# A change to a kernel

A Trainium2 kernel in raw Bass. Each change is traced through the code before it is run; then its result is given, and at the end why.

## The inputs

From the reference program:

~~~python
kernel_name = 'mk_decoder_postln_d1_seqx_r8_4dee4f'
~~~

The reference program's inputs, by name, type and shape:

~~~text
x: float32 [16, 56, 128]
ctx_768: float32 [16, 1500, 96]
L0_attn_in_proj_w: float32 [128, 288]
L0_attn_conv_w: float32 [4, 1, 288]
L0_attn_conv_b: float32 [288]
L0_attn_theta: float32 [1, 1, 32, 4, 4]
L0_attn_decay_slopes: float32 [28]
L0_attn_anchor_slopes: float32 [4]
L0_attn_score_scale: float32 [32]
L0_attn_deriv_logits: float32 [3]
L0_attn_norm_scale: float32 [32]
L0_attn_W_re: float32 [16, 4]
L0_attn_W_im: float32 [16, 4]
L0_attn_out_proj_w: float32 [128, 128]
L0_xattn_Wq: float32 [128, 128]
L0_xattn_bq: float32 [128]
L0_xattn_Wk: float32 [96, 128]
L0_xattn_bk: float32 [128]
L0_xattn_Wv: float32 [96, 128]
L0_xattn_bv: float32 [128]
L0_ffn_Wr: float32 [8, 128]
L0_ffn_br: float32 [8]
L0_ffn_W1: float32 [8, 512, 128]
L0_ffn_b1: float32 [8, 512]
L0_ffn_W2: float32 [8, 128, 512]
L0_ffn_b2: float32 [8, 128]
L0_ffn_gamma: float32 [128]
L0_ffn_beta: float32 [128]
~~~

## The kernel

This version passes the check below. Parts that the changes do not touch are left out, as marked.

~~~python
from contextlib import ExitStack
from math import log, pi, sqrt
import numpy as np
import concourse.bass as bass
from concourse import mybir
ALU = mybir.AluOpType
ACT = mybir.ActivationFunctionType
AX = mybir.AxisListType
F32 = mybir.dt.float32
F16 = mybir.dt.float16
U32 = mybir.dt.uint32
B, L, D = 16, 56, 128
K, H, M = 32, 4, 4
TAPS = 4
SK, DC = 1500, 96
E, F = 8, 512
T = B * L
HALVES = 2
HB = B // HALVES
HW = HB * L
PAIRS = B // 2
PT = 2 * L
PPH = PAIRS // HALVES
GAP = 64
GT = GAP + L
KP, KC = 125, 12
SN = 500
SB = SK // SN
FC = F // 128
HT = 128
WS = 16.0
# ... lines 32 to 40 stand in the diff
    at, n = {}, 0
    for name, width in names:
# ... lines 43 to 45 left out
class Own:
    def __init__(self, eng, sem):
        self.eng, self.sem, self.base, self.n = eng, sem, 0, 0
    def turn(self, base):
        self.base, self.n = base, 0
    def mark(self, ins):
        ins.then_inc(self.sem, 1)
        self.n += 1
        return self.base + self.n
    def need(self, value):
        self.eng.wait_ge(self.sem, value)
def decoder_kernel(nc, x_T, x_tok, ctx, ctx_T, first, conv_w, small, w_1, w_2, out):
    with ExitStack() as stack:
        def sb(name, shape, dt=F32):
            return stack.enter_context(nc.sbuf_tensor(name, shape, dt))
        def sem(name):
            return stack.enter_context(nc.semaphore(name))
        bank = stack.enter_context(nc.psum_tensor("bank", [128, 8, 512], F32))
        at1, n1 = places(FIRST)
# ... lines 65 to 76 stand in the diff
        time_w = sb("time_w", [128, L])
        reset = sb("reset", [128, M * HW])
        cst = sb("cst", [128, 4])
        sp = sb("sp", [128, 4])
# ... lines 81 to 108 stand in the diff
        qk_sb = sb("qk_sb", [DC + 1, PT])
        neg_max = sb("neg_max", [128, 1])
        u_sb = sb("u_sb", [GT, DC + 1])
        uT_sb = sb("uT_sb", [DC + 1, PT])
        rden = sb("rden", [PT, 1])
        res = sb("res", [PT, D])
        x2_now = sb("x2_now", [PT, D])
        stat = sb("stat", [PT, PAIRS, 6])
        mv = sb("mv", [PT, PAIRS, 2])
# ... lines 118 to 134 stand in the diff
        top = sb("top", [PT, PAIRS, 8])
        topi = sb("topi", [PT, PAIRS, 8], U32)
        topf = sb("topf", [PT, PAIRS, 2])
        tsm = sb("tsm", [PT, 6, PAIRS])
        rw = sb("rw", [PT, PAIRS, E])
        rws = sb("rws", [PT, PAIRS, E])
# ... lines 141 to 148 stand in the diff
        s_ctxT = [sem(f"ctxT_loaded_{s}") for s in range(2)]
        s_w = [sem(f"expert_weights_loaded_{s}") for s in range(4)]
        s_zero = sem("pads_set")
        s_cst = sem("constants_set")
# ... lines 153 to 159 stand in the diff
        s_sd = sem("small_dve")
        s_gate = sem("gate_read")
        s_phase = sem("phase_reduced")
        s_trig = sem("sines_done")
        s_turns = sem("whole_turns_done")
        s_poly = sem("weighted_polynomial_done")
        s_im = sem("sin_terms_done")
        s_sum = sem("sums_done")
        s_sq = sem("squares_done")
        s_blk = sem("group_weights_ready")
        s_y = sem("y_done")
# ... lines 171 to 179 left out
        s_x1T = sem("x1T_ready")
        own_v, own_a, own_g = sem("vector_own"), sem("scalar_own"), sem("gpsimd_own")
# ... lines 182 to 195 left out
        m_pad = sem("hidden_pads_set")
        mo_v = sem("vector_experts_own")
# ... lines 198 to 211 stand in the diff
                for j in range(2):
                    sp_.dma_start(ctxT_slot[0:DC, s, j, :], ctx_T[2 * i + j]).then_inc(s_ctxT[s], 16)
            def ctx_rows(i, s):
                for j in range(2):
                    sp_.dma_start(ctx_slot[:, s, j, :, 0:DC],
                                  ctx[2 * i + j]).then_inc(s_ctx[s], 16)
            def load_w(which, e, s):
                src = (w_1, w_2)[which][e]
                sp_.dma_start(w_raw[:, s, which, :], src).then_inc(s_w[2 * which + s], 16)
# ... lines 221 to 226 left out
            with sp_.Fori(0, PAIRS // 2 - 1) as t:
                for s in range(2):
                    sp_.wait_ge(a_s, 2 * t + s + 1)
                    ctx_pair(2 * t + s + 2, s)
                    sp_.wait_ge(a_pv, 2 * t + s + 1)
                    ctx_rows(2 * t + s + 2, s)
            with sp_.Fori(0, E // 2 - 1) as t:
                for s in range(2):
                    for which in range(2):
                        sp_.wait_ge(m_wl, 4 * t + 2 * s + 1 + which)
                        load_w(which, 2 * t + s + 2, s)
            for half in range(HALVES):
                w = slice(half * PPH, (half + 1) * PPH)
                sp_.wait_ge(f_out, half + 1)
                sp_.dma_start(out.rearrange("(i p) d -> p i d", p=PT)[:, w, :], x1[:, w, :]).then_inc(s_store, 16)
# ... lines 242 to 268 stand in the diff
                        j = n * M + m
# ... lines 270 to 287 stand in the diff
            def query_keys(i):
                pe.wait_ge(a_qsb, i + 1)
                pe.matmul(bank[0:DC + 1, 7, 128:128 + PT], par("w_k"), q_sb[:], start=True, stop=True).then_inc(a_qk, 1)
            def scores(i, s, turn):
                pe.wait_ge(a_qksb, i + 1)
                pe.wait_ge(s_ctxT[s], turn)
                for j, rows in ((0, GAP), (1, L)):
                    for n in range(SB):
                        mm = pe.matmul(bank[j * GAP:j * GAP + rows, n, 0:SN], qk_sb[:, j * L:j * L + rows],
                                       ctxT_slot[:, s, j, n * SN:(n + 1) * SN], start=True, stop=True)
                mm.then_inc(a_s, 1)
            def turn_weights(i):
                pe.wait_ge(a_exp, i + 1)
                for c in range(KC):
                    mm = pe.transpose(bank[0:KP, 3 + c // 4, (c % 4) * GT:(c % 4 + 1) * GT],
                                      exp_sb[:, c * KP:(c + 1) * KP], ident[0:GT, 0:GT])
                    if c % 4 == 3:
                        mm.then_inc(a_t, 1)
            def context_sum(i, s, turn, after_first):
# ... lines 307 to 310 left out
                for j, rows in ((0, GAP), (1, L)):
                    for c in range(KC):
                        mm = pe.matmul(bank[j * GAP:j * GAP + rows, 6, 0:DC + 1],
                                       expT_sb[:, c, j * GAP:j * GAP + rows], ctx_slot[:, s, j, c, :],
                                       start=(c == 0), stop=(c == KC - 1))
                mm.then_inc(a_pv, 1)
            def turn_sum(i):
                pe.wait_ge(a_u, i + 1)
                pe.transpose(bank[0:DC + 1, 7, 256:256 + GT], u_sb[:], ident[0:GT, 0:GT]).then_inc(a_ut, 1)
            def values(i):
                pe.wait_ge(a_utsb, i + 1)
                pe.matmul(bank[0:PT, 6, 128:128 + D + 1], uT_sb[:], w_v[:], start=True, stop=True).then_inc(a_r, 1)
            def turn_x2(i):
                pe.wait_ge(a_x2, i + 1)
                pe.transpose(bank[:, 7, 384:384 + PT], x2_now[:], ident[0:PT, 0:PT]).then_inc(a_x2t, 1)
            def attend_turn(i, s, ctx_now, ctxT_next, first=False, last=False):
# ... lines 327 to 333 left out
                if not first:
# ... lines 335 to 337 left out
                if not last:
                    if not first:
                        pe.wait_ge(a_utsb, i)
                    query_keys(i + 1)
                if not first:
                    values(i - 1)
                if not last:
# ... lines 345 to 355 stand in the diff
                attend_turn(2 * t + 2, 0, 32 * t + 32, 32 * t + 64)
            attend_turn(PAIRS - 1, 1, 16 * PAIRS, None, last=True)
# ... lines 358 to 362 left out
            def hidden(e, s, first=False):
                pe.wait_ge(m_wl, 2 * e + 1)
                for f in range(FC):
                    fs = slice(f * 128, (f + 1) * 128)
                    if not (first and f < 2):
                        pe.wait_ge(m_relu, 8 * e + 2 * f - 2)
                    for n, (w, x) in enumerate(((w1h, x2h), (w1h, x2l), (w1l, x2h))):
                        for c in range(HALVES):
                            mm = pe.matmul(bank[:, 2 * (f % 2) + c, 0:HW], w[:, s, fs],
                                           x[:, c * HW:(c + 1) * HW], start=(n == 0), stop=(n == 2))
                            if n == 2:
                                mm.then_inc(m_l1, 1)
            def outs(e, s):
                pe.wait_ge(m_wl, 2 * e + 2)
                pe.wait_ge(m_hl, 8 * e + 8)
                for half in range(HALVES):
                    pe.wait_ge(m_acc, 2 * e + 1 + half)
                    for j in range(PPH):
                        for f in range(FC):
                            for n, (h_, w_) in enumerate(((hh, w2h), (hh, w2l), (hl, w2h))):
                                mm = pe.matmul(bank[:, 4 + 2 * s + half, j * D:(j + 1) * D],
                                               h_[:, s, f, half * PPH + j, :], w_[:, s, f, :],
                                               start=(f == 0 and n == 0), stop=(f == FC - 1 and n == 2))
                    mm.then_inc(m_l2, 1)
            pe.wait_ge(a_x2T, PAIRS + 1)
            for i in range(PAIRS):
                mm = pe.matmul(bank[0:PT, 4, i * E:(i + 1) * E], x2T[:, i * PT:(i + 1) * PT], par("w_r"),
                               start=True, stop=True)
            mm.then_inc(m_log, 1)
# ... lines 392 to 394 left out
            for i in range(PAIRS):
                mm = pe.transpose(bank[0:E, 4 + i // PPH, (i % PPH) * PT:(i % PPH + 1) * PT], rw[:, i, :],
                                  ident[0:PT, 0:PT])
            mm.then_inc(m_rt, 1)
            pe.wait_ge(m_rwT, 1)
            for i in range(PAIRS):
                mm = pe.matmul(bank[0:PT, 6 + i // PPH, (i % PPH) * D:(i % PPH + 1) * D],
                               rwT[:, i * PT:(i + 1) * PT], par("b_2", E), start=True, stop=True)
            mm.then_inc(m_l2, 2)
# ... lines 404 to 412 left out
        def _(act):
            own = Own(act, own_a)
            act.preload_act_table_set("natural_log_exp_and_others")
            act.wait_ge(s_sd, 1)
            nc.scalar.activation(sp[:, 1:2], sp[:, 0:1], ACT.Exp, scale=-1.0).then_inc(s_sp, 1)
            nc.scalar.activation(dsm[:, 4:7], dsm[:, 0:3], ACT.Exp).then_inc(s_sp, 1)
            act.wait_ge(s_sp, 1)
            act.wait_ge(s_cst, 1)
            nc.scalar.activation(sp[:, 2:3], sp[:, 1:2], ACT.Ln, bias=cst[:, C_ONE:C_ONE + 1]).then_inc(s_sp, 1)
# ... lines 422 to 451 stand in the diff
                    if c:
                        act.wait_ge(s_ss, c)
                    w = slice(n * M * HW, (n + 1) * M * HW)
                    nc.scalar.activation(squares[:, w], sums[:, w], ACT.Square).then_inc(s_sq, 1)
            def factor(c):
                act.wait_ge(s_v, c + 1)
                a = own.mark(nc.scalar.activation(sc[:, c, :], sc[:, c, :], ACT.Ln, scale=2.0 ** -V_DOWN))
                own.need(a)
                nc.scalar.activation(sc[:, c, :], sc[:, c, :], ACT.Exp, scale=-0.5,
                                     bias=cst[:, C_FACTOR:C_FACTOR + 1]).then_inc(s_f, 1)
            def inv_std(own_, var, tmp, to, done):
# ... lines 463 to 483 stand in the diff
                nc.scalar.activation(q_sb[:], bank[:, 7, 0:PT], ACT.Identity, bias=qbias[:],
                                     scale=1.0 / sqrt(D)).then_inc(a_qsb, 1)
            def attend_turn(i, first=False, last=False):
                act.wait_ge(a_max, i + 1)
                nc.scalar.activation(exp_sb.rearrange("q (n k) -> q n k", n=SB), bank[0:GT, 0:SB, 0:SN], ACT.Exp,
                                     bias=neg_max[0:GT, :]).then_inc(a_exp, 1)
# ... lines 490 to 492 left out
                nc.scalar.copy(expT_sb[:, 0:4, :], bank[0:KP, 3, 0:4 * GT].rearrange("p (c q) -> p c q", c=4)
                               ).then_inc(a_et, 1)
                if not first:
                    after_sum(i - 1)
            def after_sum(i):
                act.wait_ge(a_ut, i + 1)
                nc.scalar.copy(uT_sb[:].rearrange("d (j l) -> d j l", j=2),
                               bank[0:DC + 1, 7, 256:256 + 2 * GAP].rearrange("d (j l) -> d j l", j=2)[:, :, 0:L]
                               ).then_inc(a_utsb, 1)
                act.wait_ge(a_res, i + 1)
# ... lines 503 to 508 stand in the diff
                attend_turn(2 * t + 1)
                attend_turn(2 * t + 2)
# ... lines 511 to 513 left out
            def relu(e, s, first=False):
                nc.scalar.copy(b1_now[:, s, :], b1_at(e)).then_inc(m_b1, 1)
                for f in range(FC):
                    for c in range(HALVES):
# ... lines 518 to 523 left out
                        nc.scalar.activation(hh[:, s, f, c * PPH:(c + 1) * PPH, 0:PT], bank[:, g % 4, 0:HW]
                                             .rearrange("p (j t) -> p j t", j=PPH), ACT.Relu, scale=1.0 / WS,
                                             bias=b1_now[:, s, f:f + 1])
                        if not (first and g < 4):
                            act.wait_ge(m_hl, 8 * e + g - 3)
                        nc.scalar.activation(hid[:, g % 4, :], bank[:, g % 4, 0:HW], ACT.Relu, scale=1.0 / WS,
                                             bias=b1_now[:, s, f:f + 1]).then_inc(m_relu, 1)
# ... lines 531 to 534 left out
            nc.scalar.activation(tsm[:, 1, :], tsm[:, 0, :], ACT.Exp).then_inc(m_e, 1)
            relu(0, 0, first=True)
            act.wait_ge(m_rt, 1)
            nc.scalar.copy(rwT[:].rearrange("e (h t) -> e h t", h=2), bank[0:E, 4:6, 0:HW]).then_inc(m_rwT, 1)
# ... lines 539 to 547 left out
        def _(dve):
# ... lines 549 to 551 left out
            ones = own.mark(V.memset(w_v[:, D:D + 1], 0.0))
            V.memset(cst[:, C_EPS:C_EPS + 1], LN_EPS)
            V.memset(cst[:, C_HALFPI:C_HALFPI + 1], pi / 2)
            V.memset(cst[:, C_FACTOR:C_FACTOR + 1], -0.5 * V_DOWN * log(2.0) - log(2.0))
            V.memset(cst[:, C_ONE:C_ONE + 1], 1.0).then_inc(s_cst, 1)
# ... lines 557 to 567 stand in the diff
            V.tensor_scalar(dsm[:, 0:3], par("deriv"), dsm[:, 3:4], None, ALU.subtract).then_inc(s_sd, 1)
            own.mark(V.tensor_scalar(theta_t[:], par("theta"), 1.0 / (2 * pi), None, ALU.mult))
            dve.wait_ge(s_sp, 3)
            a = own.mark(V.scalar_tensor_tensor(sp[:, 3:4], par("slope"), 0.0, sp[:, 2:3], ALU.max, ALU.add))
# ... lines 572 to 585 stand in the diff
            own.need(a)
            for j in range(2 * M):
                ins = V.tensor_tensor(w_blk[:, j, :].rearrange("p (k h) -> p k h", k=K),
                                      w_rin[:, j, :].unsqueeze(1).broadcast_to([128, K, H]),
# ... lines 590 to 631 stand in the diff
                a = own.mark(V.tensor_scalar(sc[:, c, :], sums[:, 2 * W:2 * W + HW], 1e-4, sqrt(LN_EPS),
                                             ALU.max, ALU.mult))
                own.need(a)
                return own.mark(V.tensor_tensor(sc[:, c, :], sc[:, c, :], sc[:, c, :], ALU.mult))
            def split(which, e, s, turn, own_):
                raw = w_raw[:, s, which, :]
                high, low = ((w1h[:, s, :], w1l[:, s, :]),
                             (w2h[:, s].rearrange("p f d -> p (f d)"), w2l[:, s].rearrange("p f d -> p (f d)")))[which]
                dve.wait_ge(s_w[2 * which + s], turn)
# ... lines 641 to 669 stand in the diff
                                             .rearrange("p (j d) -> p j d", j=PPH), xtok[:, w, :], ALU.add))
                own.need(a)
                for j in range(c * PPH, (c + 1) * PPH):
                    a = own.mark(V.bn_stats(stat[:, j, :], x1[:, j, :]))
                own.need(a)
# ... lines 675 to 686 stand in the diff
                dve.wait_ge(a_qk, i + 1)
                V.tensor_copy(qk_sb[:], bank[0:DC + 1, 7, 128:128 + PT]).then_inc(a_qksb, 1)
            def maximum(i):
                dve.wait_ge(a_s, i + 1)
                V.tensor_reduce(neg_max[0:GT, :], bank[0:GT, 0:SB, 0:SN], AX.XY, ALU.max,
                                negate=True).then_inc(a_max, 1)
            def x2T_copy(i):
                dve.wait_ge(a_x2t, i + 1)
                V.tensor_copy(x2T[:, bass.ds(i * PT, PT)], bank[:, 7, 384:384 + PT]).then_inc(a_x2T, 1)
            def sum_copy(i):
                dve.wait_ge(a_pv, i + 1)
                V.tensor_copy(u_sb[:], bank[0:GT, 6, 0:DC + 1]).then_inc(a_u, 1)
# ... lines 699 to 703 left out
            def attended(i, second):
# ... lines 705 to 718 left out
                V.tensor_scalar(x2_now[:], res[:], mv[:, 0, 0:1], rstd[:, 0:1], ALU.subtract,
                                ALU.mult).then_inc(a_x2, 1)
            def attend_turn(i, first=False, second=False, last=False):
                maximum(i)
                if not first and not second:
                    x2T_copy(i - 2)
                if not first:
                    sum_copy(i - 1)
                turned_copy(i)
                if not last:
                    query_keys(i + 1)
# ... lines 730 to 735 stand in the diff
                loop.turn(6 * t - 3)
# ... lines 737 to 745 left out
            def hidden_low(e, s):
                for f in range(FC):
                    for c in range(HALVES):
# ... lines 749 to 751 left out
                        V.tensor_tensor(hl[:, s, f, w, 0:PT], hid[:, g % 4, :].rearrange("p (j t) -> p j t", j=PPH),
                                        hh[:, s, f, w, 0:PT], ALU.subtract).then_inc(m_hl, 1)
            def add_outs(e, s):
                for half in range(HALVES):
                    dve.wait_ge(m_l2, 2 * e + half + 3)
                    dve.wait_ge(m_acc, 2 * e + half + 3)
                    for j in range(PPH):
                        i = half * PPH + j
                        wt = rws[:, i, bass.ds(e, 1)]
                        ins = V.scalar_tensor_tensor(acc[:, i, :], bank[0:PT, 4 + 2 * s + half, j * D:(j + 1) * D],
                                                     wt, acc[:, i, :], ALU.mult, ALU.add)
                    ins.then_inc(m_acc, 1)
# ... lines 764 to 773 left out
            V.tensor_tensor(tsm[:, 0, :], top[:, :, 1], top[:, :, 0], ALU.subtract).then_inc(m_e, 1)
# ... lines 775 to 793 left out
            V.tensor_scalar(rws[:], rw[:], 1.0 / WS, None, ALU.mult).then_inc(m_rw, 1)
            hidden_low(0, 0)
            dve.wait_ge(m_l2, 2)
            for half in range(HALVES):
                w = slice(half * PPH, (half + 1) * PPH)
                ins = V.tensor_tensor(acc[:, w, :], bank[0:PT, 6 + half, :].rearrange("p (j d) -> p j d", j=PPH),
                                      x2[:, w, :], ALU.add)
            ins.then_inc(m_acc, 4)
# ... lines 802 to 818 left out
            for n in range(2):
                for half in range(HALVES):
# ... lines 821 to 825 left out
                    for j in range(half * PPH, (half + 1) * PPH):
                        ins = V.bn_aggr(mv[:, j, :], stat[:, j, :])
                    ins.then_inc(f_var, 1)
                for half in range(HALVES):
# ... lines 830 to 832 left out
                    for j in range(half * PPH, (half + 1) * PPH):
                        ins = V.tensor_scalar(to[:, j, :], acc[:, j, :], mv[:, j, 0:1], rstd[:, j:j + 1],
                                              ALU.subtract, ALU.mult)
                    if n:
                        ins.then_inc(f_out, 1)
# ... lines 838 to 845 left out
                    a = own.mark(V.tensor_tensor(acc[:, w, :], acc[:, w, :], x2b[:, w, :], ALU.add))
                    own.need(a)
        @block.gpsimd
        def _(pool):
            own = Own(pool, own_g)
            G = nc.gpsimd
            G.memset(xpad[:, :, 0:TAPS - 1], 0.0).then_inc(s_zero, 1)
            for s in range(2):
                a = own.mark(G.memset(ctx_slot[:, s, :, :, DC:DC + 1], 1.0))
            own.need(a)
            G.memset(ctxT_slot[DC:DC + 1], 1.0).then_inc(s_ones, 1)
# ... lines 857 to 878 stand in the diff
                pool.wait_ge(a_x2, i + 1)
                G.tensor_copy(x2[:, bass.ds(i, 1), :].rearrange("p i d -> p (i d)"), x2_now[:]).then_inc(a_x2s, 1)
                pool.wait_ge(a_x2T, i + 2)
                xs = bass.ds(i * PT, PT)
                a = loop.mark(G.tensor_copy(x2h[:, xs], x2T[:, xs]))
                loop.need(a)
                G.tensor_tensor(x2l[:, xs], x2T[:, xs], x2h[:, xs], ALU.subtract).then_inc(a_x2s, 1)
            with pool.Fori(0, PAIRS) as i:
# ... lines 887 to 893 stand in the diff
    return nc
def kernel(x, ctx_768, L0_attn_in_proj_w, L0_attn_conv_w, L0_attn_conv_b, L0_attn_theta, L0_attn_decay_slopes,
# ... lines 896 to 901 left out
    def f32(a):
        return np.asarray(a)
    def rows(a):
        return np.broadcast_to(f32(a).reshape(1, -1), (128, f32(a).size))
    def pad(a):
        a = f32(a)
        return np.concatenate([a, np.zeros((128 - a.shape[0], a.shape[1]), a.dtype)])
    x = f32(x)
    w_in, cw, cb = f32(L0_attn_in_proj_w), f32(L0_attn_conv_w).reshape(TAPS, -1), f32(L0_attn_conv_b).reshape(1, -1)
    w_in, cw, cb = (np.concatenate([a[:, :2 * D], np.repeat(a[:, 2 * D:], H, axis=1)], axis=1) for a in (w_in, cw, cb))
    group = np.arange(128) // H
    pos = np.arange(L)
    dist = np.where((np.arange(128) < H * (K - 4))[:, None], (L - 1 - pos)[None], pos[None]).astype(np.float32)
# ... lines 915 to 920 stand in the diff
        "score_scale": np.repeat(f32(L0_attn_score_scale), H)[:, None],
        "deriv": rows(L0_attn_deriv_logits),
        "norm_scale": np.tile(ns, (K, 1)),
        "w_ri": np.tile(w_ri.reshape(H, 2 * M * H), (K, 1)),
        "group_mask": (group[:, None] == group[None]).astype(np.float32),
        "ident": np.eye(128, dtype=np.float32),
        "w_out": f32(L0_attn_out_proj_w),
        "w_q": f32(L0_xattn_Wq),
        "b_q": f32(L0_xattn_bq)[:, None],
        "w_k": np.concatenate([f32(L0_xattn_Wk), f32(L0_xattn_bk)[None]]).T,
        "w_v": pad(np.concatenate([f32(L0_xattn_Wv), f32(L0_xattn_bv)[None]])),
        "w_r": f32(L0_ffn_Wr).T,
        "b_r": rows(L0_ffn_br),
        "gamma": rows(L0_ffn_gamma),
        "beta": rows(L0_ffn_beta),
        "b_1": f32(L0_ffn_b1).reshape(E * FC, 128).T,
        "b_2": pad(L0_ffn_b2),
        "iota": rows(np.arange(E, dtype=np.float32)),
    }
    ctx = f32(ctx_768)
    arrays = {
        "x_T": x.reshape(T, D).T,
# ... lines 943 to 950 stand in the diff
    }
    arrays = {name: np.ascontiguousarray(a) for name, a in arrays.items()}
# ... lines 953 to 955 left out
    out = nc.dram_tensor("out", (T, D), F32, kind="ExternalOutput").ap()
    decoder_kernel(nc, *args, out)
    ran = run_bass_kernel_spmd(nc, [arrays], core_ids=[0])
    return ran.results[0]["out"].reshape(B, L, D)
~~~

## The check

Each version is built for the chip and then run in the instruction-level simulator with its race detector on. The run must end, and the outputs must be finite and agree with the reference within bounds. A version can fail by a data race, a semaphore race, a deadlock, NaN or inf, wrong values, a read of memory that it has not written, or a refusal by the build. The simulator fills memory that was never written with NaN and refuses most reads of bytes that still belong to an earlier tile.

## Change 1, to the kernel above

~~~diff
--- before.py
+++ after.py
@@ -32,9 +32,8 @@
 MAGIC = 1.5 * 2.0 ** 23
 LN_EPS = 1e-5
 V_DOWN = 20
-FIRST = [("w_in", 3 * D), ("conv_b", 3)]
-SMALL = [("theta", M), ("slope", 1), ("dist", L), ("score_scale", 1), ("deriv", 3), ("norm_scale", 2 * M),
-         ("w_ri", 2 * M * H), ("group_mask", D), ("ident", D), ("w_out", D), ("w_q", D), ("b_q", 1),
+FIRST = [("w_in", 3 * D), ("conv_b", 3), ("theta", M), ("slope", 1), ("dist", L), ("score_scale", 1), ("deriv", 3)]
+SMALL = [("norm_scale", 2 * M), ("w_ri", 2 * M * H), ("group_mask", D), ("ident", D), ("w_out", D), ("w_q", D), ("b_q", 1),
          ("w_k", DC + 1), ("w_v", D), ("w_r", E), ("b_r", E), ("gamma", D), ("beta", D), ("b_1", E * FC),
          ("b_2", D), ("iota", E)]
 def places(names):
@@ -65,12 +64,12 @@
         at2, n2 = places(SMALL)
         first_sb = sb("first_sb", [128, n1])
         small_sb = sb("small_sb", [128, n2])
-        convw_sb = sb("convw_sb", [128, TAPS, 3 * D])
+        convw_sb = sb("convw_sb", [128, 3, TAPS, D])
         def par(name, rows=128):
             a, b = at1[name] if name in at1 else at2[name]
             return (first_sb if name in at1 else small_sb)[0:rows, a:b]
         ident = par("ident")
-        w_conv = sb("w_conv", [128, TAPS, 3 * D])
+        w_conv = sb("w_conv", [128, 3, TAPS, D])
         w_blk = sb("w_blk", [128, 2 * M, D])
         w_rin = sb("w_rin", [128, 2 * M, H])
         w_v = sb("w_v", [DC + 1, D + 1])
@@ -81,28 +80,32 @@
         dsm = sb("dsm", [128, 12])
         theta_t = sb("theta_t", [128, M])
         sbias = sb("sbias", [128, 1])
-        gbias = sb("gbias", [128, 1])
         qbias = sb("qbias", [128, 1])
         xpad = sb("xpad", [128, B, L + TAPS - 1])
         xtok = sb("xtok", [PT, PAIRS, D])
         x1 = sb("x1", [PT, PAIRS, D])
         x1T = sb("x1T", [128, T])
-        x2 = sb("x2", [PT, PAIRS, D])
-        x2T = sb("x2T", [128, T])
-        x2h = sb("x2h", [128, T], F16)
-        x2l = sb("x2l", [128, T], F16)
+        rows_late = sb("rows_late", [128, 2 * PAIRS * D])
+        x2 = rows_late[0:PT, 0:PAIRS * D].rearrange("p (i d) -> p i d", i=PAIRS)
+        x2b = rows_late[0:PT, PAIRS * D:].rearrange("p (i d) -> p i d", i=PAIRS)
+        turned_late = sb("turned_late", [128, 2 * T])
+        x2T = turned_late[:, 0:T]
+        x2h = turned_late[:, T:T + T // 2].bitcast(F16)
+        x2l = turned_late[:, T + T // 2:].bitcast(F16)
         xv = sb("xv", [128, HALVES, HW])
         xg = sb("xg", [128, HALVES, HW])
         sc = sb("sc", [128, HALVES, HW])
         gate = sb("gate", [128, HALVES, HW])
-        q0 = sb("q0", [128, HW])
-        ph = sb("ph", [128, M, HW])
-        pc = sb("pc", [128, M, HW])
+        ph_0 = sb("ph_0", [128, M, HW])
+        pc_0 = sb("pc_0", [128, M, HW])
+        ph = [ph_0[:], turned_late[:, 0:M * HW].rearrange("p (m w) -> p m w", m=M)]
+        pc = [pc_0[:], rows_late[:, 0:M * HW].rearrange("p (m w) -> p m w", m=M)]
         work = max((2 * M + 1) * HW, FC * PAIRS * HT)
         terms = sb("terms", [128, work])
         sums = sb("sums", [128, work])
         squares = sb("squares", [128, 2 * M * HW])
         y_gated = sb("y_gated", [128, HALVES, HW])
+        poly = [sb("poly_0", [128, HW])[:], y_gated[:, 1, :]]
         ctx_slot = sb("ctx_slot", [KP, 2, 2, KC, DC + 1])
         ctxT_slot = sb("ctxT_slot", [DC + 1, 2, 2, SK])
         q_sb = sb("q_sb", [128, PT])
@@ -118,17 +121,16 @@
         lnv = sb("lnv", [PT, PAIRS])
         rstd = sb("rstd", [PT, PAIRS])
         exp_sb = squares[0:GT, 0:SK]
-        expT_sb = ph[0:KP].rearrange("p m w -> p (m w)")[:, 0:KC * GT].rearrange("p (c q) -> p c q", c=KC)
+        expT_sb = ph_0[0:KP].rearrange("p m w -> p (m w)")[:, 0:KC * GT].rearrange("p (c q) -> p c q", c=KC)
         w_raw = sb("w_raw", [128, 2, 2, F])
         w1h = sb("w1h", [128, 2, F], F16)
         w1l = sb("w1l", [128, 2, F], F16)
         w2h = sb("w2h", [128, 2, FC, D], F16)
         w2l = sb("w2l", [128, 2, FC, D], F16)
-        hid = pc[:]
+        hid = pc_0[:]
         nh = 2 * FC * PAIRS * HT
         hh = terms[:, 0:nh // 2].bitcast(F16).rearrange("p (s f j t) -> p s f j t", s=2, f=FC, j=PAIRS)
         hl = sums[:, 0:nh // 2].bitcast(F16).rearrange("p (s f j t) -> p s f j t", s=2, f=FC, j=PAIRS)
-        x2b = sb("x2b", [PT, PAIRS, D])
         carrier = sb("carrier", [128, 1])
         b1_now = sb("b1_now", [128, 2, FC])
         logit = sb("logit", [PT, PAIRS, E])
@@ -141,8 +143,8 @@
         rwT = sb("rwT", [E, T])
         acc = xtok
         s_in = sem("first_params_loaded")
-        s_cw = sem("conv_weights_loaded")
-        s_xT = sem("x_transposed_loaded")
+        s_cw = [sem(f"conv_weights_loaded_{g}") for g in range(3)]
+        s_xT = [sem(f"x_transposed_loaded_{c}") for c in range(HALVES)]
         s_par = sem("small_params_loaded")
         s_xtok = sem("x_tokens_loaded")
         s_ctx = [sem(f"ctx_loaded_{s}") for s in range(2)]
@@ -153,7 +155,8 @@
         s_ones = sem("context_ones_set")
         s_convw = sem("conv_folded")
         s_z = sem("z_done")
-        s_zact = sem("z_read")
+        s_xv = sem("values_read")
+        s_sc = sem("scores_read")
         s_score = sem("score_clipped")
         s_p = sem("score_exp")
         s_sp = sem("small_act")
@@ -198,14 +201,24 @@
         f_var, f_rstd, f_out = sem("final_variance_ready"), sem("final_rstd_ready"), sem("final_ready")
         s_store = sem("stored")
         block = stack.enter_context(nc.Block())
-        Y_BANK, SS_BANK, O_BANK, T_BANK = (6, 0), (7, 1), (2, 3), (5, 4)
+        VALUE, GATE, SCORE = range(3)
+        Z_ORDER = [(c, g) for g in (VALUE, SCORE, GATE) for c in range(HALVES)]
+        Z = {cg: n for n, cg in enumerate(Z_ORDER)}
+        Y_BANK, SS_BANK, O_BANK, T_BANK = (6, 4), (7, 5), (3, 3), (6, 4)
         C_EPS, C_HALFPI, C_FACTOR, C_ONE = range(4)
         @block.sync
         def _(sp_):
             sp_.dma_start(first_sb[:], first).then_inc(s_in, 16)
-            sp_.dma_start(convw_sb[:].rearrange("p k n -> p (k n)"), conv_w.partition_broadcast(128)).then_inc(s_cw, 16)
+            def taps(g):
+                sp_.dma_start(convw_sb[:, g].rearrange("p k n -> p (k n)"),
+                              conv_w[g * TAPS * D:(g + 1) * TAPS * D].partition_broadcast(128)).then_inc(s_cw[g], 16)
+            taps(VALUE)
             sp_.wait_ge(s_zero, 1)
-            sp_.dma_start(xpad[:, :, TAPS - 1:], x_T.rearrange("p (b l) -> p b l", b=B)).then_inc(s_xT, 16)
+            for c in range(HALVES):
+                sp_.dma_start(xpad[:, c * HB:(c + 1) * HB, TAPS - 1:],
+                              x_T.rearrange("p (b l) -> p b l", b=B)[:, c * HB:(c + 1) * HB]).then_inc(s_xT[c], 16)
+            taps(SCORE)
+            taps(GATE)
             sp_.dma_start(small_sb[:], small).then_inc(s_par, 16)
             sp_.dma_start(xtok[:], x_tok.rearrange("(i p) d -> p i d", p=PT)).then_inc(s_xtok, 16)
             def ctx_pair(i, s):
@@ -242,27 +255,26 @@
             sp_.wait_ge(s_store, 16 * HALVES)
         @block.tensor
         def _(pe):
-            def project(c):
-                for g in range(3):
-                    for k in range(TAPS):
-                        mm = pe.matmul(bank[:, 3 * c + g, 0:HW], w_conv[:, k, g * D:(g + 1) * D],
-                                       xpad[:, HB * c:HB * (c + 1), k:k + L], start=(k == 0), stop=(k == TAPS - 1))
-                    mm.then_inc(s_z, 1)
-            pe.wait_ge(s_xT, 16)
-            pe.wait_ge(s_convw, 1)
-            project(0)
-            project(1)
-            for c in range(HALVES):
+            for n, (c, g) in enumerate(Z_ORDER):
+                if g == VALUE:
+                    pe.wait_ge(s_xT[c], 16)
+                pe.wait_ge(s_convw, n // HALVES + 1)
+                for k in range(TAPS):
+                    mm = pe.matmul(bank[:, Z[c, g], 0:HW], w_conv[:, g, k, :],
+                                   xpad[:, HB * c:HB * (c + 1), k:k + L], start=(k == 0), stop=(k == TAPS - 1))
+                mm.then_inc(s_z, 1)
+            def group_sums(c):
                 pe.wait_ge(s_blk, 1)
                 for n in range(2):
                     pe.wait_ge(s_sum, 3 * c + 1 + n)
                     if c and n == 0:
-                        pe.wait_ge(s_zact, 3)
+                        pe.wait_ge(s_gate, 2)
                     for m in range(M):
                         j = n * M + m
                         mm = pe.matmul(bank[:, Y_BANK[c], 0:HW], w_blk[:, j, :], sums[:, j * HW:(j + 1) * HW],
                                        start=(j == 0), stop=(j == 2 * M - 1))
-                mm.then_inc(s_y, 1)
+                    mm.then_inc(s_y, 1)
+            def group_squares(c):
                 for n in range(2):
                     pe.wait_ge(s_sq, 2 * c + 1 + n)
                     for m in range(M):
@@ -270,18 +282,24 @@
                         mm = pe.matmul(bank[:, SS_BANK[c], 0:HW], par("group_mask"),
                                        squares[:, j * HW:(j + 1) * HW], start=(j == 0), stop=(j == 2 * M - 1))
                 mm.then_inc(s_ss, 1)
-            for c in range(HALVES):
+            def project_out(c):
                 pe.wait_ge(s_yg, c + 1)
                 for j in range(PPH):
                     mm = pe.matmul(bank[0:PT, O_BANK[c], j * D:(j + 1) * D], y_gated[:, c, j * PT:(j + 1) * PT],
                                    par("w_out"), start=True, stop=True)
                 mm.then_inc(s_o, 1)
-            for c in range(HALVES):
+            def turn_x1(c):
                 pe.wait_ge(s_x1, c + 1)
                 for j in range(PPH):
                     mm = pe.transpose(bank[:, T_BANK[c], j * PT:(j + 1) * PT], x1[:, c * PPH + j, :],
                                       ident[0:PT, 0:PT])
                 mm.then_inc(s_x1t, 1)
+            group_sums(0)
+            group_squares(0)
+            group_sums(1)
+            project_out(0)
+            group_squares(1)
+            turn_x1(0)
             def query(i):
                 pe.matmul(bank[:, 7, 0:PT], par("w_q"), x1T[:, bass.ds(i * PT, PT)],
                           start=True, stop=True).then_inc(a_q, 1)
@@ -345,11 +363,14 @@
                     scores(i + 1, 1 - s, ctxT_next)
                 if not first:
                     turn_x2(i - 1)
+            pe.wait_ge(s_x1T, 1)
+            query(0)
+            project_out(1)
+            query_keys(0)
+            pe.wait_ge(s_ones, 1)
+            scores(0, 0, 32)
+            turn_x1(1)
             pe.wait_ge(s_x1T, 2)
-            pe.wait_ge(s_ones, 1)
-            query(0)
-            query_keys(0)
-            scores(0, 0, 32)
             attend_turn(0, 0, None, 32, first=True)
             with pe.Fori(0, PAIRS // 2 - 1) as t:
                 attend_turn(2 * t + 1, 1, 32 * t + 32, 32 * t + 64)
@@ -422,30 +443,31 @@
             act.wait_ge(s_sd, 2)
             nc.scalar.activation(time_w[:], par("dist"), ACT.Exp, scale=sp[:, 3:4]).then_inc(s_sp, 1)
             act.wait_ge(s_in, 16)
-            for c in range(HALVES):
-                act.wait_ge(s_z, 3 * c + 1)
-                nc.scalar.activation(xv[:, c, :], bank[:, 3 * c, 0:HW], ACT.Identity,
-                                     bias=par("conv_b")[:, 0:1]).then_inc(s_zact, 1)
-                act.wait_ge(s_z, 3 * c + 2)
-                gr = own.mark(nc.scalar.activation(xg[:, c, :], bank[:, 3 * c + 1, 0:HW], ACT.Identity,
+            def read_values(c):
+                act.wait_ge(s_z, Z[c, VALUE] + 1)
+                nc.scalar.activation(xv[:, c, :], bank[:, Z[c, VALUE], 0:HW], ACT.Identity,
+                                     bias=par("conv_b")[:, 0:1]).then_inc(s_xv, 1)
+            def read_scores(c):
+                act.wait_ge(s_z, Z[c, SCORE] + 1)
+                act.wait_ge(s_sd, 3)
+                nc.scalar.activation(sc[:, c, :], bank[:, Z[c, SCORE], 0:HW], ACT.Identity, bias=sbias[:],
+                                     scale=par("score_scale")).then_inc(s_sc, 1)
+            def exponentials(c):
+                act.wait_ge(s_score, c + 1)
+                nc.scalar.activation(sc[:, c, :], sc[:, c, :], ACT.Exp).then_inc(s_p, 1)
+            def read_gates(c):
+                act.wait_ge(s_z, Z[c, GATE] + 1)
+                gr = own.mark(nc.scalar.activation(xg[:, c, :], bank[:, Z[c, GATE], 0:HW], ACT.Identity,
                                                    bias=par("conv_b")[:, 1:2]))
-                act.wait_ge(s_z, 3 * c + 3)
-                act.wait_ge(s_sd, 3)
-                nc.scalar.activation(sc[:, c, :], bank[:, 3 * c + 2, 0:HW], ACT.Identity, bias=sbias[:],
-                                     scale=par("score_scale")).then_inc(s_zact, 2)
                 own.need(gr)
                 nc.scalar.activation(gate[:, c, :], xg[:, c, :], ACT.Tanh, scale=0.5).then_inc(s_gate, 1)
-                act.wait_ge(s_score, c + 1)
-                nc.scalar.activation(sc[:, c, :], sc[:, c, :], ACT.Exp).then_inc(s_p, 1)
             def sines(c):
                 act.wait_ge(s_phase, c + 1)
-                if c:
-                    act.wait_ge(s_sum, 3 * c - 2)
-                a = own.mark(nc.scalar.activation(pc[:], ph[:], ACT.Abs))
+                a = own.mark(nc.scalar.activation(pc[c], ph[c], ACT.Abs))
                 own.need(a)
-                nc.scalar.activation(pc[:], pc[:], ACT.Sin, scale=-1.0,
+                nc.scalar.activation(pc[c], pc[c], ACT.Sin, scale=-1.0,
                                      bias=cst[:, C_HALFPI:C_HALFPI + 1]).then_inc(s_trig, 1)
-                nc.scalar.activation(ph[:], ph[:], ACT.Sin).then_inc(s_trig, 1)
+                nc.scalar.activation(ph[c], ph[c], ACT.Sin).then_inc(s_trig, 1)
             def square(c):
                 for n in range(2):
                     act.wait_ge(s_sum, 3 * c + 1 + n)
@@ -463,21 +485,31 @@
                 a = own_.mark(nc.scalar.activation(tmp, var, ACT.Ln, bias=cst[0:PT, C_EPS:C_EPS + 1]))
                 own_.need(a)
                 nc.scalar.activation(to, tmp, ACT.Exp, scale=-0.5).then_inc(done, 1)
-            act.preload_act_table_set("trig_and_small")
-            sines(0)
-            square(0)
-            sines(1)
-            square(1)
-            act.preload_act_table_set("natural_log_exp_and_others")
-            factor(0)
-            factor(1)
-            for c in range(HALVES):
+            def mix_inv_std(c):
                 w = slice(c * PPH, (c + 1) * PPH)
                 act.wait_ge(s_var, c + 1)
                 inv_std(own, mv[:, w, 1], lnv[:, w], rstd[:, w], s_rstd)
-            for c in range(HALVES):
+            def x1T_copy(c):
                 act.wait_ge(s_x1t, c + 1)
                 nc.scalar.copy(x1T[:, c * HW:(c + 1) * HW], bank[:, T_BANK[c], 0:HW]).then_inc(s_x1T, 1)
+            read_values(0)
+            read_values(1)
+            read_scores(0)
+            exponentials(0)
+            act.preload_act_table_set("trig_and_small")
+            read_scores(1)
+            sines(0)
+            sines(1)
+            exponentials(1)
+            read_gates(0)
+            read_gates(1)
+            square(0)
+            act.preload_act_table_set("natural_log_exp_and_others")
+            square(1)
+            factor(0)
+            mix_inv_std(0)
+            factor(1)
+            x1T_copy(0)
             loop = Own(act, loop_a)
             def queries(i):
                 act.wait_ge(a_q, i + 1)
@@ -503,6 +535,8 @@
                 inv_std(loop, mv[:, 0, 1:2], lnv[:, 0:1], rstd[:, 0:1], a_rstd)
             act.wait_ge(s_sd, 4)
             queries(0)
+            mix_inv_std(1)
+            x1T_copy(1)
             attend_turn(0, first=True)
             with act.Fori(0, PAIRS // 2 - 1) as t:
                 loop.turn(2 * t)
@@ -557,11 +591,12 @@
             own.need(ones)
             own.mark(V.memset(reset[:].rearrange("p (n l) -> p n l", l=L)[:, :, 0:1], 0.0))
             own.mark(V.memset(w_v[DC:DC + 1, D:D + 1], 1.0))
+            def fold(g):
+                dve.wait_ge(s_cw[g], 16)
+                V.tensor_tensor(w_conv[:, g], par("w_in")[:, g * D:(g + 1) * D].unsqueeze(1)
+                                .broadcast_to([128, TAPS, D]), convw_sb[:, g], ALU.mult).then_inc(s_convw, 1)
             dve.wait_ge(s_in, 16)
-            dve.wait_ge(s_cw, 16)
-            V.tensor_tensor(w_conv[:], par("w_in").unsqueeze(1).broadcast_to([128, TAPS, 3 * D]), convw_sb[:],
-                            ALU.mult).then_inc(s_convw, 1)
-            dve.wait_ge(s_par, 16)
+            fold(VALUE)
             own.mark(V.scalar_tensor_tensor(sp[:, 0:1], par("slope"), -1.0, par("slope"), ALU.mult, ALU.max))
             a = own.mark(V.tensor_reduce(dsm[:, 3:4], par("deriv"), AX.X, ALU.max))
             own.need(a)
@@ -572,14 +607,17 @@
             own.need(a)
             V.tensor_scalar(sp[:, 3:4], sp[:, 3:4], -1.0, None, ALU.mult).then_inc(s_sd, 1)
             V.tensor_tensor(sbias[:], par("conv_b")[:, 2:3], par("score_scale"), ALU.mult).then_inc(s_sd, 1)
+            a = own.mark(V.tensor_reduce(dsm[:, 7:8], dsm[:, 4:7], AX.X, ALU.add))
+            own.need(a)
+            a = own.mark(V.reciprocal(dsm[:, 7:8], dsm[:, 7:8]))
+            own.need(a)
+            a = own.mark(V.tensor_scalar(dsm[:, 8:11], dsm[:, 4:7], dsm[:, 7:8], None, ALU.mult))
+            own.need(a)
+            a = own.mark(V.tensor_scalar(dsm[:, 11:12], dsm[:, 10:11], -1.0, None, ALU.mult))
+            fold(SCORE)
+            fold(GATE)
+            dve.wait_ge(s_par, 16)
             V.tensor_scalar(qbias[:], par("b_q"), 1.0 / sqrt(D), None, ALU.mult).then_inc(s_sd, 1)
-            a = own.mark(V.tensor_reduce(dsm[:, 7:8], dsm[:, 4:7], AX.X, ALU.add))
-            own.need(a)
-            a = own.mark(V.reciprocal(dsm[:, 7:8], dsm[:, 7:8]))
-            own.need(a)
-            a = own.mark(V.tensor_scalar(dsm[:, 8:11], dsm[:, 4:7], dsm[:, 7:8], None, ALU.mult))
-            own.need(a)
-            a = own.mark(V.tensor_scalar(dsm[:, 11:12], dsm[:, 10:11], -1.0, None, ALU.mult))
             a = own.mark(V.tensor_copy(w_v[:, 0:D], par("w_v", DC + 1)))
             a = own.mark(V.tensor_tensor(w_rin[:], par("w_ri").rearrange("p (j h) -> p j h", j=2 * M),
                                          par("norm_scale").unsqueeze(2).broadcast_to([128, 2 * M, H]), ALU.mult))
@@ -590,42 +628,47 @@
                                       par("group_mask").rearrange("p (k h) -> p k h", k=K), ALU.mult)
             ins.then_inc(s_blk, 1)
             W = M * HW
+            def clip(c):
+                dve.wait_ge(s_sc, c + 1)
+                V.tensor_scalar(sc[:, c, :], sc[:, c, :], 20.0, -20.0, ALU.min, ALU.max).then_inc(s_score, 1)
             def gates(c):
-                dve.wait_ge(s_zact, 3 * c + 3)
-                V.tensor_scalar(sc[:, c, :], sc[:, c, :], 20.0, -20.0, ALU.min, ALU.max).then_inc(s_score, 1)
                 dve.wait_ge(s_gate, c + 1)
                 own.mark(V.scalar_tensor_tensor(gate[:, c, :], gate[:, c, :], 1.0, xg[:, c, :], ALU.add, ALU.mult))
             def weights(c):
                 pw = terms[:, 2 * W:2 * W + HW]
-                a = own.mark(V.tensor_scalar(q0[:], xv[:, c, :], dsm[:, 11:12], dsm[:, 9:10], ALU.mult, ALU.add))
+                q0 = poly[c]
+                a = own.mark(V.tensor_scalar(q0, xv[:, c, :], dsm[:, 11:12], dsm[:, 9:10], ALU.mult, ALU.add))
                 own.need(a)
-                a = own.mark(V.tensor_tensor(q0[:], q0[:], xv[:, c, :], ALU.mult))
+                a = own.mark(V.tensor_tensor(q0, q0, xv[:, c, :], ALU.mult))
                 dve.wait_ge(s_p, c + 1)
                 dve.wait_ge(s_sp, 4)
                 b = own.mark(V.tensor_tensor(pw.rearrange("p (b l) -> p b l", b=HB),
                                              sc[:, c, :].rearrange("p (b l) -> p b l", b=HB),
                                              time_w[:].unsqueeze(1).broadcast_to([128, HB, L]), ALU.mult))
                 own.need(b)
-                V.scalar_tensor_tensor(q0[:], q0[:], dsm[:, 8:9], pw, ALU.add, ALU.mult).then_inc(s_poly, 1)
+                V.scalar_tensor_tensor(q0, q0, dsm[:, 8:9], pw, ALU.add, ALU.mult).then_inc(s_poly, 1)
             def phases(c):
                 dve.wait_ge(s_turns, c + 1)
                 for m in range(M):
-                    a = own.mark(V.scalar_tensor_tensor(ph[:, m, :], xv[:, c, :], par("theta")[:, m:m + 1],
-                                                        ph[:, m, :], ALU.mult, ALU.subtract))
+                    a = own.mark(V.scalar_tensor_tensor(ph[c][:, m, :], xv[:, c, :], par("theta")[:, m:m + 1],
+                                                        ph[c][:, m, :], ALU.mult, ALU.subtract))
                 own.need(a)
-                V.tensor_scalar(ph[:], ph[:], 3.1415925, -3.1415925, ALU.min, ALU.max).then_inc(s_phase, 1)
+                V.tensor_scalar(ph[c], ph[c], 3.1415925, -3.1415925, ALU.min, ALU.max).then_inc(s_phase, 1)
             def run_sums(c):
                 dve.wait_ge(s_trig, 2 * c + 1)
-                a = own.mark(V.tensor_tensor(terms[:, 0:W].rearrange("p (m w) -> p m w", m=M), pc[:],
-                                             q0[:].unsqueeze(1).broadcast_to([128, M, HW]), ALU.mult))
+                a = own.mark(V.tensor_tensor(terms[:, 0:W].rearrange("p (m w) -> p m w", m=M), pc[c],
+                                             poly[c].unsqueeze(1).broadcast_to([128, M, HW]), ALU.mult))
                 own.need(a)
                 if c:
-                    dve.wait_ge(s_y, c)
-                    dve.wait_ge(s_sq, 2 * c)
+                    dve.wait_ge(s_y, 2 * c - 1)
+                    dve.wait_ge(s_sq, 2 * c - 1)
                 V.tensor_tensor_scan(sums[:, 0:W], reset[:], terms[:, 0:W], 0.0, ALU.mult, ALU.add).then_inc(s_sum, 1)
                 b = own.mark(V.tensor_tensor_scan(sums[:, 2 * W:2 * W + HW], reset[:, 0:HW],
                                                   terms[:, 2 * W:2 * W + HW], 0.0, ALU.mult, ALU.add))
                 dve.wait_ge(s_im, c + 1)
+                if c:
+                    dve.wait_ge(s_y, 2 * c)
+                    dve.wait_ge(s_sq, 2 * c)
                 V.tensor_tensor_scan(sums[:, W:2 * W], reset[:], terms[:, W:2 * W], 0.0, ALU.mult,
                                      ALU.add).then_inc(s_sum, 2)
                 own.need(b)
@@ -641,29 +684,17 @@
                 a = own_.mark(V.tensor_scalar(high, raw, WS, None, ALU.mult))
                 own_.need(a)
                 V.scalar_tensor_tensor(low, raw, WS, high, ALU.mult, ALU.subtract).then_inc(m_wl, 1)
-            gates(0)
-            gates(1)
-            weights(0)
-            phases(0)
-            dens = [run_sums(0)]
-            weights(1)
-            phases(1)
-            dens.append(run_sums(1))
-            split(0, 0, 0, 16, own)
-            split(1, 0, 0, 16, own)
-            split(0, 1, 1, 16, own)
-            for c in range(HALVES):
+            def variance(c):
                 dve.wait_ge(s_ss, c + 1)
                 own.need(dens[c])
                 V.scalar_tensor_tensor(sc[:, c, :], bank[:, SS_BANK[c], 0:HW], 1.0 / (2 * H * M), sc[:, c, :],
                                        ALU.mult, ALU.add).then_inc(s_v, 1)
-            for c in range(HALVES):
+            def gated(c):
                 dve.wait_ge(s_f, c + 1)
                 a = own.mark(V.tensor_tensor(gate[:, c, :], gate[:, c, :], sc[:, c, :], ALU.mult))
                 own.need(a)
                 V.tensor_tensor(y_gated[:, c, :], bank[:, Y_BANK[c], 0:HW], gate[:, c, :], ALU.mult).then_inc(s_yg, 1)
-            dve.wait_ge(s_xtok, 16)
-            for c in range(HALVES):
+            def mixed(c):
                 w = slice(c * PPH, (c + 1) * PPH)
                 dve.wait_ge(s_o, c + 1)
                 a = own.mark(V.tensor_tensor(x1[:, w, :], bank[0:PT, O_BANK[c], 0:PPH * D]
@@ -675,12 +706,32 @@
                 for j in range(c * PPH, (c + 1) * PPH):
                     ins = V.bn_aggr(mv[:, j, :], stat[:, j, :])
                 ins.then_inc(s_var, 1)
-            for c in range(HALVES):
+            def mixed_norm(c):
                 dve.wait_ge(s_rstd, c + 1)
                 for j in range(c * PPH, (c + 1) * PPH):
                     ins = V.tensor_scalar(x1[:, j, :], x1[:, j, :], mv[:, j, 0:1], rstd[:, j:j + 1],
                                           ALU.subtract, ALU.mult)
                 ins.then_inc(s_x1, 1)
+            clip(0)
+            phases(0)
+            weights(0)
+            clip(1)
+            phases(1)
+            dens = [run_sums(0)]
+            weights(1)
+            dens.append(run_sums(1))
+            gates(0)
+            gates(1)
+            dve.wait_ge(s_xtok, 16)
+            variance(0)
+            split(0, 0, 0, 16, own)
+            gated(0)
+            split(1, 0, 0, 16, own)
+            split(0, 1, 1, 16, own)
+            mixed(0)
+            mixed_norm(0)
+            variance(1)
+            gated(1)
             V.memset(carrier[:], 0.0).then_inc(a_x2T, 1)
             loop = Own(dve, loop_v)
             def query_keys(i):
@@ -730,6 +781,8 @@
                 if not first:
                     attended(i - 1, not second)
             query_keys(0)
+            mixed(1)
+            mixed_norm(1)
             attend_turn(0, first=True)
             attend_turn(1, second=True)
             with dve.Fori(1, PAIRS // 2 - 1) as t:
@@ -857,22 +910,21 @@
             pool.wait_ge(s_ones, 1)
             pool.wait_ge(s_cst, 1)
             for c in range(HALVES):
-                pool.wait_ge(s_zact, 3 * c + 1)
+                pool.wait_ge(s_xv, c + 1)
                 pool.wait_ge(s_sd, 2)
-                if c:
-                    pool.wait_ge(s_im, c)
                 for m in range(M):
-                    a = own.mark(G.tensor_scalar(ph[:, m, :], xv[:, c, :], theta_t[:, m:m + 1], MAGIC,
+                    a = own.mark(G.tensor_scalar(ph[c][:, m, :], xv[:, c, :], theta_t[:, m:m + 1], MAGIC,
                                                  ALU.mult, ALU.add))
                 own.need(a)
-                G.tensor_scalar(ph[:], ph[:], -MAGIC, 2 * pi, ALU.add, ALU.mult).then_inc(s_turns, 1)
+                G.tensor_scalar(ph[c], ph[c], -MAGIC, 2 * pi, ALU.add, ALU.mult).then_inc(s_turns, 1)
+            for c in range(HALVES):
                 pool.wait_ge(s_trig, 2 * c + 2)
                 pool.wait_ge(s_poly, c + 1)
                 if c:
                     pool.wait_ge(s_sum, 3 * c)
                 W = M * HW
-                ins = G.tensor_tensor(terms[:, W:2 * W].rearrange("p (m w) -> p m w", m=M), ph[:],
-                                      q0[:].unsqueeze(1).broadcast_to([128, M, HW]), ALU.mult)
+                ins = G.tensor_tensor(terms[:, W:2 * W].rearrange("p (m w) -> p m w", m=M), ph[c],
+                                      poly[c].unsqueeze(1).broadcast_to([128, M, HW]), ALU.mult)
                 ins.then_inc(s_im, 1)
             loop = Own(pool, loop_g)
             def keep(i):
@@ -887,7 +939,7 @@
                 loop.turn(i)
                 keep(i)
             pool.wait_ge(a_x2s, 2 * PAIRS)
-            G.tensor_tensor(x2b[:], x2[:], par("beta", PT).unsqueeze(1).broadcast_to([PT, PAIRS, D]),
+            G.tensor_tensor(x2b, x2, par("beta", PT).unsqueeze(1).broadcast_to([PT, PAIRS, D]),
                             ALU.add).then_inc(m_x2b, 1)
             for x in (hh, hl):
                 G.memset(x.rearrange("p s f j t -> p (s f j) t")[:, :, PT:HT], 0.0).then_inc(m_pad, 1)
@@ -915,6 +967,8 @@
     w_ri = np.concatenate([f32(L0_attn_W_re).reshape(H, M, H), f32(L0_attn_W_im).reshape(H, M, H)], axis=1)
     ns = f32(L0_attn_norm_scale).reshape(2, H, M).transpose(1, 0, 2).reshape(H, 2 * M)
     small = {
+        "w_in": w_in,
+        "conv_b": cb.reshape(3, 128).T,
         "theta": f32(L0_attn_theta).reshape(128, M),
         "slope": np.repeat(np.concatenate([f32(L0_attn_decay_slopes), f32(L0_attn_anchor_slopes)]), H)[:, None],
         "dist": dist,
@@ -943,8 +997,8 @@
         "x_tok": x.reshape(T, D),
         "ctx": ctx.reshape(B, KP, KC, DC),
         "ctx_T": ctx.reshape(B, KP, KC, DC).transpose(0, 3, 2, 1).reshape(B, DC, SK),
-        "first": np.concatenate([w_in, cb.reshape(3, 128).T], axis=1),
-        "conv_w": cw.reshape(-1),
+        "first": np.concatenate([small[name] for name, _ in FIRST], axis=1),
+        "conv_w": cw.reshape(TAPS, 3, D).transpose(1, 0, 2).reshape(-1),
         "small": np.concatenate([small[name] for name, _ in SMALL], axis=1),
         "w_1": f32(L0_ffn_W1).transpose(0, 2, 1),
         "w_2": f32(L0_ffn_W2).reshape(E, D, FC, 128).transpose(0, 3, 2, 1).reshape(E, 128, FC * D),
~~~

### Trace

1. The diff, hunk by hunk.
- `FIRST` gains theta, slope, dist, score_scale and deriv; `SMALL` loses them.
- `convw_sb` and `w_conv` become [128, 3, TAPS, D].
- `x2`, `x2b` move into `rows_late`; `x2T`, `x2h`, `x2l` into `turned_late`; `ph` and `pc` get two buffers, the second ones being those regions; `q0` becomes `poly`, whose second entry is `y_gated[:, 1, :]`.
- `expT_sb` and `hid` take `ph_0` and `pc_0`.
- `s_cw`, `s_xT` become lists; `s_zact` splits into `s_xv`, `s_sc`.
- New bank tables: `Z`, Y (6,4), SS (7,5), O (3,3), T (6,4).
- Sync: per-group taps, x in halves.
- PE: projections in `Z_ORDER`, out-projection and x1 transposes split per half, query(0) and scores(0) moved early.
- ACT and DVE: bodies split into functions and reordered.
- Pool: both halves' turns come first, then the sin terms.
- Host: packing of `first` and `conv_w`.

2. Loads. Do new layouts match? `first` is packed in `FIRST` order, 384+3+4+1+56+1+3 = 452 columns, the same order as `places(FIRST)`. `conv_w` is transposed to (group, tap, D), and `taps(g)` takes 512 elements from `g * TAPS * D`. DVE's `dve.wait_ge(s_in, 16)` precedes slope, deriv and theta; ACT's `dist` read follows `act.wait_ge(s_sd, 2)`, which DVE raises after `s_in`. These close.

3. Projections. `s_convw` goes 1 (VALUE), 2 (SCORE), 3 (GATE). PE waits `n // HALVES + 1`: n=0,1 gives 1, n=2,3 gives 2, n=5 gives 3. The order matches `fold`. Each `s_cw[g]` and `s_xT[c]` has one DMA of 16, so no shared count. Pads: the sync engine waits `s_zero` before the x loads. Closed.

4. PSUM banks. Z occupies 0..5: values 0,1, scores 2,3, gates 4,5.
- Y(1) in bank 4 and SS(1) in bank 5 wait `pe.wait_ge(s_gate, 2)`; each tanh follows `own.need(gr)`, so the gate reads of banks 4 and 5 are over.
- O(0) in bank 3 waits `s_yg` 1; DVE's `gated(0)` comes after `clip(1)`, which waited `s_sc` 2, the read of bank 3.
- T(0) in bank 6 waits `s_x1` 1, after `gated(0)` read Y(0).
- O(1) in bank 3 again: PE has already waited `s_x1` 1, after `mixed(0)` read it.
- query(0) uses bank 7; SS(0) was read by `variance(0)` earlier on that chain.
- scores(0) uses banks 0..2, read by ACT before; T(1) in bank 4 waits `s_x1` 2, after `gated(1)`.
No collision is seen.

5. Is there a cycle? ACT `exponentials(0)` needs clip(0), which needs read_scores(0) only. `sines(1)` needs phases(1), behind weights(0) (`s_p` 1, done) and clip(1) (`s_sc` 2, issued before sines). weights(1) needs `s_p` 2, after sines(1), while run_sums(0) needs `s_im` 1, obtained from sines(0) and `s_poly` 1. factor(1) needs variance(1), behind mixed_norm(0), which needs `mix_inv_std(0)`, issued earlier on ACT. DVE `query_keys(0)` needs `a_qk` 1: PE needs `s_x1T` 1 and `s_yg` 2, both earlier on their engines. mixed(1) then needs `s_o` 2, already issued. No cycle.

6. Aliases. Does `x2T` overwrite `ph[1]` early? The last reader is Pool's sin product for c=1; DVE waits `dve.wait_ge(s_im, c + 1)` = 2 before any x2T copy. `x2` over `pc[1]`: Pool writes after `a_x2`, raised by DVE long after its own cosine product. `y_gated[:, 1, :]` as poly: gated(1) follows run_sums(1), which waited `s_im` 2. `exp_sb` over `squares`: ACT waits `a_max`, behind scores on PE, which follow group_squares(1). These close.

7. `s_y` now rises per n, so the waits match the halves of `sums`. Its last region [2W, 2W+HW) is read in `run_sums` only by DVE's density op, after `own.need(b)`; closed by that wait and by `own.need(a)` there.

8. Same-engine dependencies on DVE, since neighbours moved. In `weights(c)` the last instruction is `V.scalar_tensor_tensor(q0, q0, dsm[:, 8:9], pw, ALU.add, ALU.mult).then_inc(s_poly, 1)`. It carries `s_poly`, not an own mark. The reader is the first instruction of `run_sums(c)`: a tensor_tensor of `pc[c]` and `poly[c].unsqueeze(1)`. What orders the pair?
- Before the change: weights, then phases, then run_sums. phases ends with an `own.need(a)` on marks issued after the polynomial op.
- After, c=0: weights(0), clip(1), phases(1) with its `own.need(a)`, run_sums(0). Ordered: phases(1)'s marked ops are later on the queue, and their completion is waited.
- After, c=1: `weights(1)` and then `dens.append(run_sums(1))` directly. Between them stands only `dve.wait_ge(s_trig, 2 * c + 1)`, value 3.

9. Can `s_trig` >= 3 imply that the polynomial op finished? The third `s_trig` is ACT's cosine Sin of `sines(1)`, which depends on `s_phase` 2 only. ACT issues `exponentials(1)` after `sines(1)`, and weights(1) waits `s_p` 2 from that exponential. So `s_trig` has at least reached its value independently of weights(1), and the wait says nothing about the write of `poly[1]`. No `s_poly` wait exists on DVE; only Pool waits `s_poly` c + 1. `own.need(b)` in weights(1) precedes the write.

10. Does the engine order it by itself? The Trainium skill's VectorE page says that the drain after each op does not make a same-engine read-after-write safe: measured, a following op saw the tail columns stale, and a semaphore is needed. There is no intervening DVE op here, as a wait is not one. So the write of `poly[1]` (128 x 448 fp32) and its read are unordered, on every schedule.

11. Remaining places. `dsm[:, 11:12]` is covered by the `own.need(a)` after `w_rin`, a later mark. `gate` written by `gates(0)` is read in `gated(0)` after `split(0, 0, 0, ...)`, which needs a later mark. `exponentials(1)` runs after the trig preload; the skill's ScalarE page says a compiler pass inserts a load before an activation that needs one, so cost only on that account.

12. Weighing: banks, counts, aliases and waiting chains close. The adjacent pair weights(1) / run_sums(1) does not, and it is independent of timing. The forecast is a data race on `poly[1]` in SBUF, between two Vector instructions, reported by the race detector before any value comparison.

Verdict before the run: it fails with a data race (chance of passing: 5 in 100).

### Result

The version failed with a data race.

~~~text
RaceCondition: Single-core race (core 0)
READ(y_gated) without proper synchronization with prior op WRITE(y_gated) which is DVE instruction #59, but this READ is only synchronized with DVE instructions through #58.
Prior Instruction I-1621 : DVE TensorScalarPtr wait:S[vector_own]>=32 out=[dt.float32@y_gated_set+448:[[896, 128], [1, 448]]] in=[dt.float32@y_gated_set+448:[[896, 128], [1, 448]], dt.float32@dsm_set+8:[[12, 128], [1, 1]], dt.float32@terms_set+3584:[[4096, 128], [1, 448]]] op0=AluOpType.add reverse0=False op1=AluOpType.mult reverse1=False apply_transpose=False is_tensor_scalar_addr=False is_scalar_tensor_tensor=True is_tensor_tensor_scan=False negate_second_output=False  update:S[weighted_polynomial_done]++1
Current Instruction I-1623 : DVE TensorTensor wait:S[sines_done]>=3 out=[dt.float32@terms_set:[[4096, 128], [1, 1792]]] in=[dt.float32@rows_late_set:[[2048, 128], [1, 1792]], dt.float32@y_gated_set+448:[[896, 128], [0, 4], [1, 448]]] op=AluOpType.mult  update:S[vector_own]++1
~~~

## Trying a fix

Steps 8 to 10 found this fault. Prior I-1621 is the `s_poly` write of `poly[1]`, aliased to `y_gated`, with only `vector_own` >= 32 before it; current I-1623 reads it under `sines_done` >= 3. Waiting for `s_poly` at `c + 1` before that read supplies the missing order.

~~~diff
--- before.py
+++ after.py
@@ -657,4 +657,5 @@
             def run_sums(c):
                 dve.wait_ge(s_trig, 2 * c + 1)
+                dve.wait_ge(s_poly, c + 1)
                 a = own.mark(V.tensor_tensor(terms[:, 0:W].rearrange("p (m w) -> p m w", m=M), pc[c],
                                              poly[c].unsqueeze(1).broadcast_to([128, M, HW]), ALU.mult))
~~~

`weights(c)` is the only source of `s_poly`, one increment per half and earlier on the same queue, so `c + 1` names exactly the last write of `poly[c]` and cannot block forever. No count and no space changes. What remains is a fault hidden behind this one: the later aliases of `rows_late` and `turned_late`, the reused banks 3 to 7, or the moved second-half calls. A recount of their waits shows none open, so a pass is the likelier outcome. Chance of passing: 82 in 100.

The patched version passed the check.

The run confirms that waiting for `s_poly` at `c + 1` cures the fault, and shows no second one behind it; the patched version was not run on a chip. For `c` = 0 the wait adds no order, since `own.need(a)` in `phases(1)` already covers the write. For `c` = 1 it adds only the order that the data needs. Nothing of the change is given up, and the printed code shows no other place to mend.

## Why change 1 failed

A read on the Vector engine of what the same engine wrote needs a wait or an explicit drain that covers the write. That this read needs synchronization with the write comes from the message and from the page that step 10 names. Before the change, `phases(c)` stood between `weights(c)` and `run_sums(c)` for both halves, and its `own.need(a)` waited for later DVE marks. The page gives a chip no guarantee either, but whether any of `poly[1]` would be read stale there is not known.

The trace in hindsight. Steps 8 to 10 decided it, and they hold. The last write in `weights(1)` stands behind the wait for `s_p` 2, and ACT issues `exponentials(1)` after `sines(1)`, so `s_trig` 3 is met before that write even starts.

Step 6, and with it the recount in the try, rests partly on left-out lines of the attention code. The patched version's pass settles the doubts on banks, aliases and waiting chains for the simulator only.

To carry over. When functions on one Vector queue are reordered, check for each writer and later reader, adjacent or not, that an explicit drain stands between them or that some wait between them counts the writer's own increment, that of a later compute instruction on the same queue, or one that another engine makes only after such a wait; a wait on another engine's count that does not depend on the write may be met before it.
